# A change to a kernel

A Trainium2 kernel in Tile for eight cores. Each change is traced through the code before it is run; then its result is given, and at the end why.

## The inputs

From the reference program:

~~~python
kernel_name = 'mk_hybrid_d1_jaxref_r8_30f164'
~~~

The reference program's inputs, by name, type and shape, before any split over the cores:

~~~text
L0_attn_a_x: bfloat16 [8, 256, 128]
L0_attn_a_Qw: bfloat16 [128, 128]
L0_attn_a_Kw: bfloat16 [128, 128]
L0_attn_a_Vw: bfloat16 [128, 128]
L0_attn_b_W_DQ: bfloat16 [64, 8]
L0_attn_b_W_UQ: bfloat16 [8, 64]
L0_attn_b_W_DKV: bfloat16 [128, 8]
L0_attn_b_W_UKV: bfloat16 [16, 128]
L0_attn_b_W_QR: bfloat16 [64, 8]
L0_attn_b_W_KR: bfloat16 [64, 8]
L0_attn_b_W_O: bfloat16 [8, 8]
L0_attn_b_q_norm_w: bfloat16 [8]
L0_attn_b_k_norm_w: bfloat16 [8]
L0_ffn_ln1_g: bfloat16 [128]
L0_ffn_ln1_b: bfloat16 [128]
L0_ffn_ln2_g: bfloat16 [128]
L0_ffn_ln2_b: bfloat16 [128]
L0_ffn_wq: bfloat16 [128, 128]
L0_ffn_bq: bfloat16 [128]
L0_ffn_wk: bfloat16 [128, 128]
L0_ffn_bk: bfloat16 [128]
L0_ffn_wv: bfloat16 [128, 128]
L0_ffn_bv: bfloat16 [128]
L0_ffn_wo: bfloat16 [128, 128]
L0_ffn_bo: bfloat16 [128]
L0_ffn_gate_w: bfloat16 [128, 8]
L0_ffn_gate_b: bfloat16 [8]
L0_ffn_w1: bfloat16 [8, 128, 512]
L0_ffn_b1: bfloat16 [8, 512]
L0_ffn_w2: bfloat16 [8, 512, 128]
L0_ffn_b2: bfloat16 [8, 128]
~~~

## The kernel

This version passes the check below.

~~~python
from contextlib import nullcontext
import concourse.tile as tile
from concourse import bass, mybir
F32 = mybir.dt.float32
BF16 = mybir.dt.bfloat16
I32 = mybir.dt.int32
ALU = mybir.AluOpType
ACT = mybir.ActivationFunctionType
AX = mybir.AxisListType
EPS = 1e-5
WARM = (6, 16)
AHEAD = 3
POOL_MASKS = ((2, 3), (0, 1))
FIRST = "c"
BUSY_START = 32
ACT_LN = (1, 0, 1, 0)
HELD = 1
BUSY_A = (0, 0)
BUSY_B = 2
BUSY_0 = 24
BUSY_F = 16
BUSY_H = 0
SPLIT = 6
BUSY_X = 14
DVE_EXPERTS = ((), ())
L_MIN, L_MAX = 1e-30, 1e30
def input_shard_spec():
    return {"L0_attn_a_x": (("core_a", "core_b", "hbm"), None, None)}
def kernel(tc, ins, outs):
    nc = tc.nc
    out = outs[0]
    I = {k.replace("L0_", ""): v for k, v in ins.items()}
    V, S, G, T = nc.vector, nc.scalar, nc.gpsimd, nc.tensor
    with (
        tc.tile_pool(name="const", bufs=1) as cp,
        tc.tile_pool(name="work", bufs=2) as wp,
        tc.tile_pool(name="psB", bufs=4, space=bass.MemoryType.PSUM) as pB,
        tc.tile_pool(name="psY", bufs=2, space=bass.MemoryType.PSUM) as pY,
        tc.tile_pool(name="pss", bufs=1, space=bass.MemoryType.PSUM) as pss,
    ):
        def ct(shape, name, dt=BF16):
            return cp.tile(shape, dt, name=name)
        def wt(shape, name, dt=F32, bufs=None):
            return wp.tile(shape, dt, name=name, tag=name, bufs=bufs)
        def ps_small(t, name, dt=F32):
            return pss.tile([128, 512 if dt == F32 else 1024], dt, name=name, tag="sm%d" % t)
        def ps_y(name):
            return pY.tile([128, 512], F32, name=name, tag="y")
        def ps_big(name):
            return pB.tile([128, 512], F32, name=name, tag="B")
        def row(ap):
            return ap.rearrange("(a f) -> a f", a=1)
        def col(ap):
            return ap.rearrange("(f a) -> f a", a=1)
        blk = tc.block(schedule_with_timeline_sim=True)
        blk.__enter__()
        ones = ct([128, 128], "ones")
        V.memset(ones[:], 1.0)
        ident = ct([128, 128], "ident")
        G.affine_select(out=ident[:], in_=ones[:], pattern=[[1, 128]], compare_op=ALU.is_equal, fill=0.0, base=0, channel_multiplier=-1)
        tri = ct([128, 128], "tri")
        G.affine_select(out=tri[:], in_=ones[:], pattern=[[1, 128]], compare_op=ALU.is_ge, fill=0.0, base=0, channel_multiplier=-1)
        mhalf = ct([128, 1], "mhalf", F32)
        V.memset(mhalf[:], -0.5)
        zer = ct([128, 128], "zer")
        V.memset(zer[:], 0.0)
        bpad = ct([128, 392], "bpad")
        V.memset(bpad[:], 0.0)
        b2 = ct([128, 128], "b2")
        ohp = [ct([128, 128], "ohp%d" % t) for t in range(2)]
        sp, aq = nc.sync, nc.scalar
        xin = ct([128, 2, 128], "xin")
        sp.dma_start(out=xin[:], in_=I["attn_a_x"][0].rearrange("(j p) f -> p j f", p=128))
        qkvw = [ct([128, 128], "aw%d" % i) for i in range(3)]
        for i, n in enumerate(["Qw", "Kw", "Vw"]):
            (aq, sp, aq)[i].dma_start(out=qkvw[i][:], in_=I["attn_a_" + n][:, :])
        colb = ct([128, 4], "colb")
        def load_cols(ns):
            for i, n in ns:
                sp.dma_start(out=colb[:, i:i + 1], in_=col(I["ffn_" + n]))
        w1 = ct([128, 8, 512], "w1")
        def load_w1(hh):
            sp.dma_start(out=w1[:, 4 * hh:4 * hh + 4, :], in_=I["ffn_w1"][4 * hh:4 * hh + 4].rearrange("e h f -> h e f"))
        load_cols([(2, "ln2_g"), (3, "ln2_b")])
        load_w1(0)
        load_cols([(0, "ln1_g"), (1, "ln1_b")])
        fqkv = ct([128, 384], "fqkv")
        for i, n in enumerate(["wq", "wk", "wv"]):
            sp.dma_start(out=fqkv[:, i * 128:(i + 1) * 128], in_=I["ffn_" + n][:, :])
        load_w1(1)
        for i, n in enumerate(["bq", "bk", "bv"]):
            sp.dma_start(out=bpad[0:1, i * 128:(i + 1) * 128], in_=row(I["ffn_" + n]))
        bo_bc = ct([128, 128], "bo_bc")
        sp.dma_start(out=bo_bc[:], in_=row(I["ffn_bo"]).to_broadcast([128, 128]))
        small = {}
        for n, shape, src in [
            ("wdq", [64, 8], I["attn_b_W_DQ"][:, :]), ("wuq", [8, 64], I["attn_b_W_UQ"][:, :]),
            ("wdkv", [128, 8], I["attn_b_W_DKV"][:, :]), ("wuk", [8, 128], I["attn_b_W_UKV"][0:8, :]),
            ("wuv", [8, 128], I["attn_b_W_UKV"][8:16, :]), ("wqr", [64, 8], I["attn_b_W_QR"][:, :]),
            ("wkr", [64, 8], I["attn_b_W_KR"][:, :]), ("wob", [8, 8], I["attn_b_W_O"][:, :]),
        ]:
            small[n] = ct(shape, n)
            sp.dma_start(out=small[n][:], in_=src)
        nrm = ct([2, 8], "nrm")
        sp.dma_start(out=nrm[0:1, :], in_=row(I["attn_b_q_norm_w"]))
        sp.dma_start(out=nrm[1:2, :], in_=row(I["attn_b_k_norm_w"]))
        fwo = ct([128, 128], "fwo")
        sp.dma_start(out=fwo[:], in_=I["ffn_wo"][:, :])
        gw = ct([128, 8], "gw")
        sp.dma_start(out=gw[:], in_=I["ffn_gate_w"][:, :])
        sp.dma_start(out=bpad[0:1, 384:392], in_=row(I["ffn_gate_b"]))
        lsv = ct([128, 98], "lsv", F32)
        marks = {}
        def stats(x, t):
            st = wt([128, 6], "st%d" % t)
            mv = wt([128, 2], "mv%d" % t)
            V.bn_stats(out=st[:], in_=x)
            marks["aggr"] = V.bn_aggr(out=mv[:], in_=st[:]).ins
            return mv
        def rstd(mv, eps, t, act=False):
            if act:
                ln = wt([128, 1], "ln%d" % t)
                S.activation(out=ln[:], in_=mv[:, 1:2], func=ACT.Ln, bias=eps)
                r = wt([128, 1], "r%d" % t, bufs=4)
                marks["ln"] = S.activation(out=r[:], in_=ln[:], func=ACT.Exp, scale=-0.5).ins
                return r
            u = wt([128, 1], "u%d" % t, bufs=4)
            marks["u"] = V.tensor_scalar(out=u[:], in0=mv[:, 1:2], scalar1=eps, scalar2=None, op0=ALU.add).ins
            r = wt([128, 1], "r%d" % t, bufs=4)
            marks["pow"] = G.tensor_tensor(out=r[:], in0=u[:], in1=mhalf[:], op=ALU.pow).ins
            return r
        def center_scale(dst, x, mv, r):
            marks["h"] = V.tensor_scalar(out=dst, in0=x, scalar1=mv[:, 0:1], scalar2=r[:], op0=ALU.subtract, op1=ALU.mult).ins
        def norm1(x, name, t, act):
            mv = stats(x, t)
            h = wt([128, 128], name + str(t), BF16)
            center_scale(h[:], x, mv, rstd(mv, EPS, t, act))
            return h
        def transpose_to(t, dst, h):
            p = ps_small(t, "pT", BF16)
            mark = T.transpose(p[:, 0:128], h, ident[:]).ins
            marks["hT"] = V.tensor_copy(dst, p[:, 0:128]).ins
            return mark
        def safe_PT(t, pt_of, q, ks, scale, causal):
            n = 128 * len(ks)
            s = ps_big("ssafe")
            for i, kk in enumerate(ks):
                T.matmul(s[:, i * 128:(i + 1) * 128], q, kk, start=True, stop=True)
            sb = wt([128, 256], "ssb")
            V.tensor_copy(sb[:, 0:n], s[:, 0:n])
            if causal:
                V.tensor_add(sb[:, n - 128:n], sb[:, n - 128:n], trineg[:])
            m = wt([128, 1], "msafe")
            V.tensor_reduce(out=m[:], in_=sb[:, 0:n], axis=AX.X, op=ALU.max)
            nm = wt([128, 1], "nmsafe")
            V.tensor_scalar(out=nm[:], in0=m[:], scalar1=-scale, scalar2=None, op0=ALU.mult)
            P = wt([128, 256], "Psafe", BF16)
            S.activation(out=P[:, 0:n], in_=sb[:, 0:n], func=ACT.Exp, scale=scale, bias=nm[:])
            for i in range(len(ks)):
                transpose_to(t, pt_of(i), P[:, i * 128:(i + 1) * 128])
        def keep_busy(n, rhs):
            if n:
                p = ps_big("busy")
                for _ in range(n):
                    T.matmul(p[:, 0:128], zer[:], rhs, start=True, stop=True)
        def attn_a(x, safe):
            Va, QK, res = [], [], []
            sc = float(128 ** -0.5)
            for t in range(2):
                h = norm1(x[t], "ha", t, ACT_LN[0])
                hT = wt([128, 128], "hTa", BF16)
                transpose_to(t, hT[:], h[:])
                marks["ha"] = marks["hT"]
                qp = ps_big("qp")
                for i in range(2):
                    T.matmul(qp[:, i * 128:(i + 1) * 128], qkvw[i][:], hT[:], start=True, stop=True)
                T.matmul(qp[:, 256:384], hT[:], qkvw[2][:], start=True, stop=True)
                keep_busy(0 if safe else BUSY_A[0], hT[:])
                qk = wt([128, 2, 128], "QKa", BF16)
                S.copy(qk[:], qp[:, 0:256].rearrange("p (i f) -> p i f", i=2))
                va = wt([128, 129], "Va", BF16)
                G.memset(va[:, 128:129], 1.0)
                V.tensor_copy(va[:, 0:128], qp[:, 256:384])
                Va.append(va)
                QK.append(qk)
                n = 128 * (t + 1)
                PT = wt([128, 256], "PTa", BF16)
                if safe:
                    safe_PT(t, lambda i: PT[:, i * 128:(i + 1) * 128], qk[:, 0, :], [QK[k][:, 1, :] for k in range(t + 1)], sc, True)
                else:
                    s = ps_small(t, "sa")
                    for k in range(t + 1):
                        marks["sa"] = T.matmul(s[:, k * 128:(k + 1) * 128], QK[k][:, 1, :], qk[:, 0, :], start=True, stop=True).ins
                    keep_busy(BUSY_A[1], qk[:, 1, :])
                    marks["PTa"] = S.activation(out=PT[:, 0:n], in_=s[:, 0:n], func=ACT.Exp, scale=sc).ins
                    V.tensor_mul(PT[:, n - 128:n], PT[:, n - 128:n], tri[:])
                o = ps_y("oa")
                for k in range(t + 1):
                    T.matmul(o[:, 0:129], PT[:, k * 128:(k + 1) * 128], Va[k][:], start=(k == 0), stop=(k == t))
                x1 = wt([128, 128], "x1", bufs=4)
                l = lsv[:, t:t + 1]
                V.reciprocal(l, o[:, 128:129])
                if t:
                    n0 = fnorm(res[0], 0, ACT_LN[1])
                    marks["n0"] = marks["h"]
                    marks["hT0"] = marks["hT"]
                with tc.issue_after(marks["u"]) if t else nullcontext():
                    V.scalar_tensor_tensor(out=x1[:], in0=o[:, 0:128], scalar=l, in1=x[t], op0=ALU.mult, op1=ALU.add)
                res.append(x1[:])
            return res, n0
        class Heads:
            def __init__(self, st, causal, slot, safe, t, o=None):
                self.st, self.causal, self.slot, self.safe = st, causal, slot, safe
                self.banks = [list(range(i, 16, 4)) for i in range(4)]
                self.shift = 0.0 if causal else -40.0
                self.PT = wt([128, 2, 16, 128], "PT%d" % t, BF16)
                o = ps_y("o") if o is None else o
                T.matmul(o[:, 0:144], zer[:], mx4[:, 0:2, 0:72], start=True, stop=False, skip_group_check=True)
                self.o = o
                self.ov = o[:, 0:144].rearrange("p (h d) -> p h d", d=9)
                self.left = 0
            def blocks(self, todo, hold=None):
                PT = self.PT
                prev = None
                far = len(todo) > 4
                for slot, st, diag, b in todo:
                    s = ps_big("s")
                    if hold is not None and prev is not None and (self.causal or b >= 2):
                        with tc.issue_after(marks["bd"] if self.causal and b >= HELD else hold):
                            self.st["scores"](s, b, st)
                    else:
                        self.st["scores"](s, b, st)
                    d = PT[:, slot, 4 * b:4 * b + 4, :]
                    src = s[:].rearrange("p (j w) -> p j w", w=128)
                    with tc.issue_after(marks["rb" if b >= HELD else "sq"]) if hold is not None and self.causal else nullcontext():
                        marks["exp"] = S.activation(out=d, in_=src, func=ACT.Exp, scale=float(8 ** -0.5), bias=self.shift).ins
                    if diag:
                        if b in POOL_MASKS[far]:
                            G.affine_select(out=d, in_=d, pattern=[[0, 4], [1, 128]], compare_op=ALU.is_ge, fill=0.0, base=0, channel_multiplier=-1)
                        else:
                            with tc.issue_after(marks["u0"]) if far else nullcontext():
                                V.tensor_mul(d, d, tri[:].unsqueeze(1).to_broadcast([128, 4, 128]))
                    if prev is not None:
                        self.pv(*prev)
                        if not self.causal:
                            self.idle(BUSY_H)
                        elif far and prev[0]:
                            self.idle(BUSY_B)
                    prev = slot, (b,), st["V1"]
                self.pv(*prev)
            def idle(self, n):
                for _ in range(n):
                    T.matmul(self.o[:, 0:128], zer[:], mx4[:, 0, :], start=False, stop=False, skip_group_check=True)
            def safe_blocks(self, sts):
                for b, hs in enumerate(self.banks):
                    for i, h in enumerate(hs):
                        safe_PT(0, lambda k: self.PT[:, k, 4 * b + i, :], self.st["q"](h), [st["k"](h) for st in sts], float(8 ** -0.5), self.causal)
                for k, st in enumerate(sts):
                    self.pv(k, range(4), st["V1"])
            def pv(self, slot, bs, V1):
                for b in bs:
                    for i, h in enumerate(self.banks[b]):
                        T.matmul(self.ov[:, h, :], self.PT[:, slot, 4 * b + i, :], V1[:, h, :], start=False, stop=False, skip_group_check=True)
            def divided(self, dst):
                ov = self.ov
                l = lsv[:, self.slot:self.slot + 16]
                V.reciprocal(l, ov[:, :, 8])
                V.tensor_tensor(out=dst, in0=ov[:, :, 0:8], in1=l.unsqueeze(2).to_broadcast([128, 16, 8]), op=ALU.mult)
        def v1_of(p, t):
            v1 = wt([128, 16, 9], "v1%d" % t, BF16)
            G.memset(v1[:, :, 8:9], 1.0)
            V.tensor_copy(v1[:, :, 0:8], p.rearrange("p (h d) -> p h d", d=8))
            return v1
        hc = [[ct([128, 128], "hc%d%d" % (i, t)) for t in range(2)] for i in range(2)]
        for a in hc:
            for t_ in a:
                G.memset(t_[:, 0:1], 1.0)
        def masked_q(Q, t):
            Qm = wt([128, 4, 128], "Qm%d" % t, BF16)
            V.tensor_mul(Qm[:], Q.unsqueeze(1).to_broadcast([128, 4, 128]), mxg[:])
            return Qm
        def masked_k(K, t, Km=None, between=None):
            made = 0 if Km is None else 1
            Km = wt([128, 4, 128], "Km%d" % t, BF16) if Km is None else Km
            for js in (slice(0, 1), slice(1, 4))[made:]:
                n = js.stop - js.start
                marks["Km"] = V.tensor_mul(Km[:, js, :], K.unsqueeze(1).to_broadcast([128, n, 128]), mx4[:, js, :]).ins
                if js.start == 0:
                    marks["Km0"] = marks["Km"]
                    if between is not None:
                        between()
            return Km
        def masked_by_act(p, name, m, n=4):
            d = wt([128, 4, 128], name, BF16)
            for i in range(n):
                marks["K"] = S.activation(out=d[:, i, :], in_=p, func=ACT.Identity, scale=m[:, i:i + 1]).ins
            return d
        def masked(Qm, Km):
            def scores(s, b, keys):
                for g in range(4):
                    marks["s"] = T.matmul(s[:, g * 128:(g + 1) * 128], keys["k"](b), Qm[:, g, :], start=True, stop=True).ins
            return (lambda h: Qm[:, h // 4, :]), (lambda h: Km[:, h % 4, :]), scores
        def fnorm(x, t, act=False, late=None):
            mv = stats(x, t)
            r0 = rstd(mv, EPS * EPS / (1.0 + EPS), t, act)
            marks["pow%d" % t] = marks["pow"]
            hn = hc[0][t]
            with tc.issue_after(late) if late is not None else nullcontext():
                center_scale(hn[:, 1:128], x[:, 1:128], mv, r0)
            hT = wt([128, 128], "hT%d" % t, BF16)
            marks["pT"] = transpose_to(t, hT[:], hn[:])
            return mv, hT
        def fprep(x, t, C, on_act="", busy=0, act=False, normed=None, defer=False, between=None):
            st = {"x": x}
            mv, hT = normed or fnorm(x, t, act)
            def rest():
                r1 = rstd(mv, EPS, t)
                z = wt([128, 128], "z%d" % t)
                G.tensor_scalar(out=z[:], in0=x, scalar1=mv[:, 0:1], scalar2=r1[:], op0=ALU.subtract, op1=ALU.mult)
                zb = wt([128, 128], "zb%d" % t)
                G.tensor_tensor(out=zb[:], in0=z[:], in1=bo_bc[:], op=ALU.add)
                st["zb"] = zb
            if defer:
                st["rest"] = rest
            else:
                rest()
            qk = ps_small(t, "qk")
            W = C["Wqkv"]
            T.matmul(qk[:, 128:256], W[:, 128:256], hT[:], start=True, stop=True)
            T.matmul(qk[:, 0:128], W[:, 0:128], hT[:], start=True, stop=True)
            T.matmul(qk[:, 256:384], hT[:], W[:, 256:384], start=True, stop=True)
            keep_busy(busy, hT[:])
            def q_part():
                if "q" in on_act:
                    return masked_by_act(qk[:, 0:128], "Qm%d" % t, mgf)
                Q = wt([128, 128], "Q%d" % t, BF16)
                V.tensor_copy(Q[:], qk[:, 0:128])
                return masked_q(Q[:], t)
            def k_part():
                if "k" in on_act:
                    return masked_by_act(qk[:, 128:256], "Km%d" % t, m4f)
                if "d" in on_act:
                    return masked_k(qk[:, 128:256], t)
                Km = masked_by_act(qk[:, 128:256], "Km%d" % t, m4f, 1) if "1" in on_act else None
                K = wt([128, 128], "K%d" % t, BF16)
                marks["K"] = V.tensor_copy(K[:], qk[:, 128:256]).ins
                return masked_k(K[:], t, Km)
            if "c" in on_act:
                QK = wt([128, 2, 128], "QK%d" % t, BF16)
                S.copy(QK[:], qk[:, 0:256].rearrange("p (i f) -> p i f", i=2))
                Qm = masked_q(QK[:, 0, :], t)
                Km = masked_k(QK[:, 1, :], t, None, between)
            elif t:
                Km = k_part()
                Qm = q_part()
            else:
                Qm = q_part()
                Km = k_part()
            st["q"], st["k"], st["scores"] = masked(Qm, Km)
            st["V1"] = v1_of(qk[:, 256:384], t)
            return st
        def fheads(sts, slot, safe, C, setup=None, hold=None):
            ps = []
            for t in range(2):
                hd = Heads(sts[t], False, slot + 16 * t, safe, t)
                if safe:
                    hd.safe_blocks(sts)
                else:
                    for k in range(2):
                        hd.blocks([(k, sts[k], False, b) for b in range(4)], hold if not t and not k else None)
                if t and setup is not None:
                    setup()
                ps.append(fpost(sts[t], hd, t, C))
            return ps
        def fpost(st, hd, t, C):
            x = st["x"]
            on = wt([128, 16, 8], "on%d" % t, BF16)
            hd.divided(on[:])
            oT = wt([128, 128], "oT%d" % t, BF16)
            transpose_to(t, oT[:], on[:].rearrange("p h d -> p (h d)"))
            ap = ps_small(t, "ap")
            T.matmul(ap[:, 0:128], oT[:], fwo[:], start=True, stop=True)
            x2 = wt([128, 128], "x2%d" % t)
            V.tensor_add(x2[:], ap[:, 0:128], st["zb"][:])
            mv = stats(x2[:], t)
            h2 = hc[1][t]
            center_scale(h2[:, 1:128], x2[:, 1:128], mv, rstd(mv, EPS, t))
            acc = wt([128, 128], "acc0%d" % t)
            G.tensor_tensor(out=acc[:], in0=x, in1=x2[:], op=ALU.add)
            h2T = wt([128, 128], "h2T%d" % t, BF16)
            transpose_to(t, h2T[:], h2[:])
            lg = ps_small(t, "lg")
            T.matmul(lg[:, 0:8], h2T[:], C["gwh"][:], start=True, stop=False)
            T.matmul(lg[:, 0:8], h2T[:], C["gwl"][:], start=False, stop=True)
            mx = wt([128, 1], "mx%d" % t)
            V.tensor_reduce(out=mx[:], in_=lg[:, 0:8], axis=AX.X, op=ALU.max)
            eq = wt([128, 8], "eq%d" % t)
            V.scalar_tensor_tensor(out=eq[:], in0=lg[:, 0:8], scalar=mx[:], in1=wgt[:], op0=ALU.is_ge, op1=ALU.mult)
            mx2 = wt([128, 1], "mx2%d" % t)
            V.tensor_reduce(out=mx2[:], in_=eq[:], axis=AX.X, op=ALU.max)
            oh = wt([128, 8], "oh%d" % t)
            V.tensor_scalar(out=oh[:], in0=eq[:], scalar1=mx2[:], scalar2=None, op0=ALU.is_equal)
            G.tensor_scalar(out=ohp[t][:, 0:8], in0=eq[:], scalar1=mx2[:], scalar2=None, op0=ALU.is_equal)
            return h2T, oh, acc, oT, lg
        def moe(t, st, C, dst, warm=0, spare=True):
            h2T, oh, acc, oT, lg = st
            w1s = C["w1s"]
            groups = ((0, 1, 2), (3, 4), (5, 6), (7,)) if t else ((0, 1, 2), (3, 4, 5), (6, 7))
            small_y = {5: t, 6: t, 7: 1 - t} if spare else {}
            in_big = (5, 7) if t and not spare else ()
            mids, ys, sums = {}, {}, [acc]
            def first(ex):
                for exs in groups:
                    if ex == exs[0]:
                        y = ps_small(small_y[ex], "y6") if ex in small_y else ps_big("yb") if ex in in_big else ps_y("y")
                        for i, e in enumerate(exs):
                            ys[e] = y[:, i * 128:(i + 1) * 128]
                mp = ps_big("mp")
                mid = mids[ex] = wt([128, 512], "mid", BF16, bufs=6)
                for c in range(4):
                    T.matmul(mp[:, c * 128:(c + 1) * 128], w1s[:, ex, c, :], h2T[:], start=True, stop=True)
                if ex in DVE_EXPERTS[t]:
                    V.tensor_scalar(out=mid[:], in0=mp[:], scalar1=0.0, scalar2=None, op0=ALU.max)
                else:
                    S.activation(out=mid[:], in_=mp[:], func=ACT.Relu)
            for ex in range(AHEAD):
                first(ex)
                if ex == 0:
                    for _ in range(warm):
                        T.matmul(ys[0], zer[:], oT[:], start=True, stop=True)
            T.matmul(lg[:, 128:256], ohp[t][:], ident[:], start=True, stop=True)
            ohT = wt([128, 128], "ohT%d" % t, BF16)
            S.copy(ohT[:], lg[:, 128:256])
            T.matmul(lg[:, 256:384], ohT[:], b2[:], start=True, stop=True)
            bias = wt([128, 128], "bias%d" % t)
            V.tensor_copy(bias[:], lg[:, 256:384])
            for ex in range(8):
                if ex + AHEAD < 8:
                    first(ex + AHEAD)
                for c in range(4):
                    T.matmul(ys[ex], mids[ex][:, c * 128:(c + 1) * 128], w2[:, ex, c, :], start=(c == 0), stop=(c == 3))
                for exs in groups:
                    if ex == exs[-1]:
                        for e in exs:
                            if e == 7:
                                m = wt([128, 128], "accm")
                                V.tensor_add(m[:], sums[0][:], sums[1][:])
                                V.scalar_tensor_tensor(out=dst, in0=ys[e], scalar=oh[:, e:e + 1], in1=m[:], op0=ALU.mult, op1=ALU.add)
                                continue
                            nacc = wt([128, 128], "acc", bufs=4)
                            if e == 1:
                                V.scalar_tensor_tensor(out=nacc[:], in0=ys[e], scalar=oh[:, e:e + 1], in1=bias[:], op0=ALU.mult, op1=ALU.add)
                                sums.append(nacc)
                            else:
                                V.scalar_tensor_tensor(out=nacc[:], in0=ys[e], scalar=oh[:, e:e + 1], in1=sums[e % 2][:], op0=ALU.mult, op1=ALU.add)
                                sums[e % 2] = nacc
        def bnorm(x, t):
            h = norm1(x, "hb", t, ACT_LN[2] and t == 1)
            hT = wt([128, 128], "hTb%d" % t, BF16)
            transpose_to(t, hT[:], h[:])
            return hT
        def bprep(x, hT, t, B):
            qk = ps_small(t, "qkb")
            T.matmul(qk[:, 0:128], B["q"][:], hT[:], start=True, stop=True)
            marks["qkb"] = T.matmul(qk[:, 128:256], B["k"][:], hT[:], start=True, stop=True).ins
            o = ps_y("o")
            gv = o[:, 144:400]
            T.matmul(gv[:, 0:128], B["g"][:], hT[:], start=True, stop=True)
            T.matmul(gv[:, 128:256], hT[:], B["v"][:], start=True, stop=True)
            sq = wt([128, 256], "sq%d" % t, BF16)
            marks["sq"] = S.activation(out=sq[:], in_=qk[:, 0:256], func=ACT.Square).ins
            marks["bd"] = T.matmul(qk[:, 256:512], bd[:].rearrange("p h d -> p (h d)"), sq[:], start=True, stop=True).ins
            keep_busy((BUSY_0, 0)[t], hT[:])
            rs = {}
            order = (("k", slice(384, 512)), ("q", slice(256, 384)))
            for n, c in order[::-1] if t else order:
                lr = wt([128, 128], "lr%d" % t + n)
                S.activation(out=lr[:], in_=qk[:, c], func=ACT.Ln, scale=0.125, bias=1.1920929e-07)
                rs[n] = wt([128, 128], "rb%d" % t + n)
                marks["rb"] = S.activation(out=rs[n][:], in_=lr[:], func=ACT.Exp, scale=-0.5).ins
            Kn = wt([128, 128], "Kn%d" % t)
            Q = wt([128, 128], "Qb%d" % t, BF16)
            def scaled(n, dst, c, w):
                V.scalar_tensor_tensor(out=dst[:], in0=qk[:, c], scalar=B["nw"][:, w:w + 1], in1=rs[n][:], op0=ALU.mult, op1=ALU.mult)
            both = (("k", Kn, slice(128, 256), 1), ("q", Q, slice(0, 128), 0))
            Ke = wt([128, 128], "Ke%d" % t, BF16)
            if t:
                scaled(*both[1])
                Qm = masked_q(Q[:], t)
                scaled(*both[0])
                V.tensor_add(Ke[:], gv[:, 0:128], Kn[:])
            else:
                with tc.issue_after(marks["aggr"]):
                    scaled(*both[0])
                    scaled(*both[1])
                with tc.issue_after(marks["h"]):
                    V.tensor_add(Ke[:], gv[:, 0:128], Kn[:])
                    Qm = masked_q(Q[:], t)
            q, k, scores = masked(Qm, masked_k(Ke[:], t))
            v1 = v1_of(gv[:, 128:256], t)
            return {"x": x, "o": o, "V1": v1, "q": q, "k": k, "scores": scores}
        def bheads(sts, t, slot, safe):
            hd = Heads(sts[t], True, slot + 16 * t, safe, t, sts[t]["o"])
            if safe:
                hd.safe_blocks(sts[:t + 1])
            else:
                todo = [(t, sts[t], True, b) for b in range(4)]
                if t:
                    far = [(0, sts[0], False, b) for b in range(4)]
                    todo = far[:2] + todo + far[2:]
                hd.blocks(todo, None if t else marks["qkb"])
            tmp = wt([128, 16, 8], "tmpb%d" % t)
            hd.divided(tmp[:])
            x1 = wt([128, 128], "x1%d" % t, bufs=4)
            V.tensor_add(x1[:], tmp[:].rearrange("p h d -> p (h d)"), sts[t]["x"])
            return x1[:]
        bd0 = ct([128, 16, 8], "bd0")
        bd = ct([128, 16, 8], "bd")
        msk4 = ct([128, 4], "msk4")
        mx4 = ct([128, 4, 128], "mx4")
        mg0 = ct([128, 4], "mg0")
        mskg = ct([128, 4], "mskg")
        m4f = ct([128, 4], "m4f", F32)
        mgf = ct([128, 4], "mgf", F32)
        mxg = ct([128, 4, 128], "mxg")
        wgt = ct([128, 8], "wgt", F32)
        w2 = ct([128, 8, 4, 128], "w2")
        def load_late():
            G.memset(b2[:], 0.0)
            for a in ohp:
                G.memset(a[:], 0.0)
            sp.dma_start(out=b2[0:8, :], in_=I["ffn_b2"][:, :])
            for hh in range(2):
                sp.dma_start(out=w2[:, 4 * hh:4 * hh + 4], in_=I["ffn_w2"][4 * hh:4 * hh + 4].rearrange("e (c f) h -> f e c h", c=4))
        def setup_masks():
            G.affine_select(out=bd0[:], in_=ones[:].rearrange("p (h d) -> p h d", d=8), pattern=[[-8, 16], [0, 8]], compare_op=ALU.is_ge, fill=0.0, base=0, channel_multiplier=1)
            G.affine_select(out=bd[:], in_=bd0[:], pattern=[[8, 16], [0, 8]], compare_op=ALU.is_ge, fill=0.0, base=7, channel_multiplier=-1)
            with nc.allow_low_precision("sums of zeros and one one"):
                V.tensor_reduce(out=msk4[:], in_=bd[:, :, 0].rearrange("p (g j) -> p j g", j=4), axis=AX.X, op=ALU.add)
            G.affine_select(out=mg0[:], in_=ones[:, 0:4], pattern=[[-32, 4]], compare_op=ALU.is_ge, fill=0.0, base=0, channel_multiplier=1)
            G.affine_select(out=mskg[:], in_=mg0[:], pattern=[[32, 4]], compare_op=ALU.is_ge, fill=0.0, base=31, channel_multiplier=-1)
            V.tensor_copy(m4f[:], msk4[:])
            V.tensor_copy(mgf[:], mskg[:])
            with tc.issue_after(marks["ln"]) if "ln" in marks else nullcontext():
                S.copy(mxg[:], mskg[:].unsqueeze(2).to_broadcast([128, 4, 128]))
                S.copy(mx4[:], msk4[:].unsqueeze(2).to_broadcast([128, 4, 128]))
            G.iota(wgt[:], pattern=[[-1, 8]], base=8, channel_multiplier=0, allow_small_or_imprecise_dtypes=True)
        def fold(i, name, E, scale=1.0):
            cols = ct([128, 2], name + "c", F32)
            E.tensor_scalar(out=cols[:], in0=colb[:, i:i + 2], scalar1=scale, scalar2=None, op0=ALU.mult)
            A = ct([128, 128], name)
            E.tensor_scalar(out=A[:], in0=ident[:], scalar1=cols[:, 0:1], scalar2=None, op0=ALU.mult)
            E.tensor_scalar(out=A[0:1, 1:128], in0=ones[0:1, 1:128], scalar1=cols[0:1, 0:1], scalar2=-1.0, op0=ALU.mult, op1=ALU.mult)
            E.tensor_copy(A[:, 0:1], colb[:, i + 1:i + 2])
            return A
        def setup_ffn(C):
            A = fold(0, "A1", G, (1.0 + EPS) ** -0.5)
            p = ps_big("fq")
            T.matmul(p[:, 0:384], A[:], fqkv[:], start=True, stop=True)
            W = ct([128, 384], "Wqkv")
            C["Wqkv"] = W
            def add():
                with tc.issue_after(marks["n0"]):
                    V.tensor_add(W[:], p[:, 0:384], bpad[:, 0:384])
            return add
        def setup_gate(C):
            A = C["A2"]
            p = ps_small(1, "gwp")
            T.matmul(p[:, 0:8], A[:], gw[:], start=True, stop=True)
            g32 = ct([128, 8], "g32", F32)
            V.tensor_add(g32[:], p[:, 0:8], bpad[:, 384:392])
            C["gwh"] = ct([128, 8], "gwh")
            V.tensor_copy(C["gwh"][:], g32[:])
            C["gwl"] = ct([128, 8], "gwl")
            V.tensor_sub(C["gwl"][:], g32[:], C["gwh"][:])
        def setup_w1(C, exs, pe="sa", act="PTa"):
            A = C["A2"]
            if "w1s" not in C:
                C["w1s"] = ct([128, 8, 4, 128], "w1s")
            for ex in exs:
                p = ps_big("w1p")
                with tc.issue_after(marks[pe]):
                    for c in range(4):
                        marks["w1p"] = T.matmul(p[:, c * 128:(c + 1) * 128], A[:], w1[:, ex, c * 128:(c + 1) * 128], start=True, stop=True).ins
                with tc.issue_after(marks[act]):
                    S.copy(C["w1s"][:, ex], p[:].rearrange("p (c f) -> p c f", c=4))
        def add_b1(C, es):
            G.dma_start(out=C["w1s"][0:1, es], in_=I["ffn_b1"][es].rearrange("(a e) (c f) -> a e c f", a=1, c=4), accum_op=ALU.add)
        def setup_b():
            def rep16(src, K, name):
                t = ct([K, 16, 8], name)
                V.tensor_copy(t[:], src.unsqueeze(1).to_broadcast([K, 16, 8]))
                return t[:].rearrange("p h d -> p (h d)")
            s = small
            tps = ps_small(1, "tps", BF16)
            T.transpose(tps[0:64, 0:8], s["wuq"][:], ident[0:8, 0:8])
            T.transpose(tps[:, 16:24], s["wuk"][:], ident[0:8, 0:8])
            T.transpose(tps[0:8, 32:40], s["wob"][:], ident[0:8, 0:8])
            T.transpose(tps[0:8, 48:50], nrm[:], ident[0:2, 0:2])
            wuqT = rep16(tps[0:64, 0:8], 64, "wuqT")
            wukT = rep16(tps[:, 16:24], 128, "wukT")
            woT = ct([8, 8], "woT")
            V.tensor_copy(woT[:], tps[0:8, 32:40])
            nrmT = ct([8, 2], "nrmT")
            V.tensor_copy(nrmT[:], tps[0:8, 48:50])
            ups = ps_small(1, "ups")
            T.matmul(ups[:, 0:8], s["wuv"][:], woT[:], start=True, stop=True)
            seli = rep16(ident[0:8, 0:8], 8, "seli")
            T.matmul(ups[:, 16:18], seli, nrmT[:], start=True, stop=True)
            nw = ct([128, 2], "nw", F32)
            V.tensor_copy(nw[:], ups[:, 16:18])
            urep = rep16(ups[:, 0:8], 128, "urep")
            wdkvr = rep16(s["wdkv"][:], 128, "wdkvr")
            maps = {"q": (rep16(s["wdq"][:], 64, "wdqr"), wuqT), "k": (wdkvr, wukT), "v": (wdkvr, urep),
                    "g": (rep16(s["wkr"][:], 64, "wkrr"), rep16(s["wqr"][:], 64, "wqrr"))}
            return nw, maps
        def setup_maps(nw, maps):
            p = ps_y("p_BD")
            cols = {n: slice(i * 128, i * 128 + 128) for i, n in enumerate(maps)}
            with tc.issue_after(marks["s"]):
                for n, (lhsT, rhs) in maps.items():
                    T.matmul(p[:, cols[n]], lhsT, rhs, start=True, stop=True)
            res = {"nw": nw}
            for i, n in enumerate(maps):
                res[n] = ct([128, 128], "BD" + n)
                with tc.issue_after(marks["u"]):
                    V.tensor_mul(res[n][:], p[:, cols[n]], bd[:].rearrange("p h d -> p (h d)"))
            return res
        mine = [ct([128, 128], "mine%d" % t) for t in range(2)]
        trineg = ct([128, 128], "trineg", F32)
        C, B = {}, {}
        xs = [xin[:, t, :] for t in range(2)]
        dsts = [m[:] for m in mine]
        def xo():
            return wt([128, 128], "xo", bufs=2)[:]
        def body(safe):
            keep_busy(0 if safe else BUSY_START, ones[:])
            x, n0 = attn_a(xs, safe)
            if not safe:
                setup_masks()
                with tc.issue_after(marks["ha"]):
                    C["A2"] = fold(2, "A2", V)
                setup_w1(C, range(4))
                with tc.issue_after(marks["w1p"]):
                    add_w = setup_ffn(C)
                load_late()
            if not safe:
                add_w()
                setup_w1(C, range(4, SPLIT))
            n1 = []
            st = [fprep(x[0], 0, C, FIRST, 0 if safe else BUSY_X, normed=n0, defer=True,
                        between=lambda: n1.extend(fnorm(x[1], 1, ACT_LN[1], marks["Km0"])))]
            st.append(fprep(x[1], 1, C, "", normed=n1))
            with tc.issue_after(marks["pow"]):
                st[0]["rest"]()
            if not safe:
                with tc.issue_after(marks["pow1"]):
                    add_b1(C, slice(0, SPLIT))
                kmark = marks["K"]
            if not safe:
                with tc.issue_after(kmark):
                    late = setup_b()
                    setup_gate(C)
            def setup_rest():
                setup_w1(C, range(SPLIT, 8), "s", "exp")
                add_b1(C, slice(SPLIT, 8))
            ps = fheads(st, 2, safe, C, None if safe else setup_rest)
            if not safe:
                B.update(setup_maps(*late))
            y = [xo(), xo()]
            moe(0, ps[0], C, y[0], WARM[0])
            hT = [bnorm(y[0], 0)]
            moe(1, ps[1], C, y[1], spare=False)
            hT.append(bnorm(y[1], 1))
            sb = [bprep(y[t], hT[t], t, B) for t in range(2)]
            x0 = bheads(sb, 0, 34, safe)
            n0 = fnorm(x0, 0)
            marks["u0"] = marks["u"]
            x1 = bheads(sb, 1, 34, safe)
            st = [fprep(x1, 1, C, "d", 0, ACT_LN[3])]
            marks["pT1"] = marks["pT"]
            st.insert(0, fprep(x0, 0, C, "qk", 0 if safe else BUSY_F, False, n0))
            ps = fheads(st, 66, safe, C, None, marks["pT1"])
            moe(0, ps[0], C, dsts[0], WARM[1])
            if not safe:
                flag()
            moe(1, ps[1], C, dsts[1])
        flag_i = ct([1, 1], "flag_i", I32)
        def flag():
            a = wt([128, 98], "fl_a")
            G.tensor_scalar(out=a[:], in0=lsv[:], scalar1=L_MIN, scalar2=None, op0=ALU.is_ge)
            b = wt([128, 98], "fl_b")
            G.tensor_scalar(out=b[:], in0=lsv[:], scalar1=L_MAX, scalar2=None, op0=ALU.is_le)
            G.tensor_tensor(out=b[:], in0=b[:], in1=a[:], op=ALU.mult)
            c = wt([128, 1], "fl_c", BF16)
            V.tensor_reduce(out=c[:], in_=b[:], axis=AX.X, op=ALU.min)
            p = ps_small(0, "fl_p")
            T.matmul(p[0:1, 0:1], c[:], ones[:, 0:1], start=True, stop=True)
            V.tensor_copy(flag_i[:], p[0:1, 0:1])
        S.preload_act_table_set("natural_log_exp_and_others")
        body(False)
        blk.__exit__(None, None, None)
        good = nc.values_load(flag_i[0:1, 0:1], min_val=0, max_val=128, engines=ENGS)
        with tc.If(good < 128, preferred_fallthrough_block=False):
            V.tensor_scalar(out=trineg[:], in0=ones[:], scalar1=0.0, scalar2=None, op0=ALU.mult)
            G.affine_select(out=trineg[:], in_=trineg[:], pattern=[[-1, 128]], compare_op=ALU.is_ge, fill=-1e38, base=0, channel_multiplier=1)
            body(True)
        every = ct([128, 8, 256], "every")
        parts = [every[64 * t:64 * t + 64] for t in range(2)]
        with tc.collective(replica_groups=[list(range(8))], shared_outs=[every[:]], sems=2) as cc:
            for t in range(2):
                cc.remote_dma_broadcast_einops(
                    parts[t].rearrange("q r (s f) -> q r s f", s=2), mine[t].rearrange_multi_partition("(q s) f -> q s f", s=2),
                    remote_sem=cc.sems[t], repeat="R q s f -> S q R s f",
                )
            for t in range(2):
                cc.wait_inc(cc.sems[t], 16, acquire=[parts[t]])
        view = out.rearrange("r (t q s) f -> t q r (s f)", t=2, s=2)
        for t, q in enumerate((nc.sync, nc.scalar)):
            q.dma_start(out=view[t], in_=parts[t])
E_ = mybir.EngineType
ENGS = [E_.PE, E_.Activation, E_.DVE, E_.Pool]
~~~

## The check

Each version is built for the chip and then run in the instruction-level simulator with its race detector on. The run must end, and the outputs must be finite and agree with the reference within bounds. A version can fail by a data race, a semaphore race, a deadlock, NaN or inf, wrong values, a read of memory that it has not written, or a refusal by the build. The simulator fills memory that was never written with NaN and refuses most reads of bytes that still belong to an earlier tile. Tile gives a tile its slot at its first write; tiles of one tag take their slots in the order in which the code first writes them, while other ready work may be reordered; a deadlock over slots is found when the kernel is built. The race detector takes semaphore waits and drains, with what follows from them, as order. Queue order serves between TensorE's matmuls and transposes, except in the row-tile case below; on another engine it does not order a compute instruction's write after an earlier compute instruction's read, whatever the distance. It also counts as data races, when nothing orders them, two engines on one PSUM bank and 32-partition quadrant, reads included; two matmuls from different row tiles of one tiling mode into one bank and quadrant; and two Pool instructions in which different Q7 cores both read or both write the same 16 partitions, the cores being counted from each operand's start partition. A wait on an engine's compute instruction covers its earlier compute instructions. Most reads of SBUF or PSUM bytes last written under another tensor's name are refused, padding included.

## Change 1, to the kernel above

~~~diff
--- before.py
+++ after.py
@@ -433,7 +433,8 @@
             S.copy(ohT[:], lg[:, 128:256])
             T.matmul(lg[:, 256:384], ohT[:], b2[:], start=True, stop=True)
             bias = wt([128, 128], "bias%d" % t)
-            V.tensor_copy(bias[:], lg[:, 256:384])
+            with tc.issue_after(marks["u"]):
+                V.tensor_copy(bias[:], lg[:, 256:384])
             for ex in range(8):
                 if ex + AHEAD < 8:
                     first(ex + AHEAD)
~~~

### Trace

1. There is one hunk, in `moe`. `V.tensor_copy(bias[:], lg[:, 256:384])` now sits under `with tc.issue_after(marks["u"])`. It touches the order of one DVE instruction, the PSUM tile `lg` (tag `sm0` or `sm1`, one slot each) and the SBUF tile `bias0`/`bias1` (two slots each). Shapes, indices and operands are unchanged.

2. Does the edge apply, and to what? `issue_after` adds a NoSync edge to its mark from instructions that the block traces on the mark's engine. `marks["u"]` is set by `V.tensor_scalar(out=u[:], ...)`, a DVE instruction, and the copy is also on DVE. The engines match, so each copy must be issued after that `u`. RAW and slot tracking on `lg` and `bias` are computed from accesses as before, so the edge can add order but remove none.

3. Which `u` is current at each call? `rstd` writes the key only when `act` is false.
   - First `moe(0, ...)`: `fheads` has just traced `fpost` for t=0 and then t=1, each with `rstd(mv, EPS, t)`. The mark is the `u` of `fpost` t=1.
   - First `moe(1, ..., spare=False)`: `bnorm(y[0], 0)` came between. There `ACT_LN[2] and t == 1` is False, so the mark is that norm's `u`, which depends on `y[0]`, the end of `moe(0)`.
   - Final `moe(0)` and `moe(1)`: the mark is the second `fheads`' `fpost` t=1. `flag` sets no mark.
   
   The key exists every time, and the instruction is always traced before the copy.

4. Does `body(True)` pick up a mark from outside its `If`? Its `fheads` runs `fpost` before `moe`, resetting the key inside the branch. The second call again gets it from `bnorm(y[0], 0)`. No edge crosses the branch.

5. Can the first `moe(1)` edge close a cycle? Its copy now follows stats and `u` on `y[0]`, hence the last `V.scalar_tensor_tensor(out=dst, ...)` of `moe(0)`. Does anything in `moe(0)` or `bnorm` 0 need `bias1`? `moe(0)` reads `bias0`, `acc00`, `oh0` and its own `ys`. `bnorm` 0 reads `y[0]` and uses `sm0`. None reads `bias1`, so the data edges form no cycle.

6. Could a slot close the cycle? `lg` of t=1 occupies `sm1` until its copy is done.
   - In the first `moe(0)`, `small_y` is {5: 0, 6: 0, 7: 1}, but a tile is requested only at `exs[0]`: 0, 3 and 6. Expert 6 takes `sm0`; 7 shares that tile, and `sm1` is never requested.
   - In `bnorm` 0, `transpose_to` takes `sm0`, freed once `moe(0)`'s y6 is consumed.
   - The next `sm1` user is `bnorm(y[1], 1)`, traced after the copy.

7. What about shared tags `y`, `B`, `mid` and `acc`? `moe(1)` can run its first experts on PE and ACT early, filling `mid` (6), `y` (2) and `B` (4), while its DVE sums wait. Tiles of one tag are first written in code order, so every `moe(0)` tile precedes these in its tag. A held `moe(1)` tile blocks only later code such as the `o` of `bprep`. The edge thus costs overlap only.

8. The final pair: `moe(0)` puts y6 in `sm0` after its own copy; `flag` takes `sm0` next. `moe(1)` puts expert 5 in `sm1` after its own copy releases `lg`, and expert 7 in `sm0` after `fl_p`. All run forward in code order, with the edge pointing to an older `fpost`.

9. Does delay expose a PSUM conflict? PE writes `lg[:, 256:384]`, and DVE reads it later; the next PE write to that bank belongs to a new tile and waits for the release, which depends on all accessors. Values are unchanged: `bias` is still read at e == 1 by data dependency.

10. Weighing: the riskiest spot is the first `moe(1)` copy waiting on `bnorm` 0 while holding `sm1`. It is closed by `transpose_to(t, ...)` with t=0 using `sm0` and by the group heads 0, 3, 6. Every edge runs from older to newer code. The forecast is a pass, with a small remainder for scheduling surprises.

Verdict before the run: it passes the check (chance of passing: 94 in 100).

### Result

The version deadlocked.

~~~text
concourse.bass_interp.DeadlockException: Deadlock detected!
Tile v11_3694 (needed by I-3695, InstMemset from kernel.py::271) is waiting for a slot of tag 'v11' (without tag= or offset=, a tile's tag is its name) of pool 'work' (bufs=2); all of that tag's slots are held by v11_2022, v11_3072.
Tile v10_3719 (needed by I-3720, InstMemset from kernel.py::271) is waiting for a slot of tag 'v10' (without tag= or offset=, a tile's tag is its name) of pool 'work' (bufs=2); all of that tag's slots are held by v10_1998, v10_3041.
Tile Psafe_2424 (needed by I-2425, InstActivation from kernel.py::158) is waiting for a slot of tag 'Psafe' (without tag= or offset=, a tile's tag is its name) of pool 'work' (bufs=2); all of that tag's slots are held by Psafe_2390, Psafe_2407.
Tile ssafe_2517 (needed by I-2518, InstMatmult from kernel.py::148) is waiting for a slot of tag 'B' of pool 'psB' (bufs=4); all of that tag's slots are held by ssafe_2449, ssafe_2466, ssafe_2483, ssafe_2500.
Tile ssb_2452 (needed by I-2453, InstTensorCopy from kernel.py::150) is waiting for a slot of tag 'ssb' (without tag= or offset=, a tile's tag is its name) of pool 'work' (bufs=2); all of that tag's slots are held by ssb_2418, ssb_2435.
Tile pT_2392 (needed by I-2393, InstMatmult from kernel.py::141) is waiting for a slot of tag 'sm0' of pool 'pss' (bufs=1); all of that tag's slots are held by lg_2366.
If the tiles on a line above must be live at the same time, raise bufs= for their tag or give some of them another tag.
Core 0, ins I-2394, InstTensorCopy from kernel.py::142 deadlocked waiting for instruction I-2393, InstMatmult from kernel.py::141 to complete in instruction I-2394
Core 0, ins I-2396, InstMatmult from kernel.py::141 deadlocked waiting for instruction I-2393, InstMatmult from kernel.py::141 to start in instruction I-2396
Core 0, ins I-2397, InstTensorCopy from kernel.py::142 deadlocked waiting for instruction I-2396, InstMatmult from kernel.py::141 to complete in instruction I-2397
[cut]
~~~

## Trying a fix

The `sm0` line says that `pT_2392` waits while `lg_2366` holds the only slot. `safe_blocks` calls `safe_PT(0, ...)` for both values of t, so in `body(True)` the t=1 heads transpose through `sm0`, just after `fpost` of t=0 has written its `lg` there. That `lg` is freed only after the bias copy of `moe(0)`. The added `issue_after(marks["u"])` puts this copy behind the `u` of `fpost` t=1, which needs those heads. That closes the cycle; before, the copy could run early. The `Psafe`, `ssafe` and `ssb` lines are the heads backing up, and the `v10` and `v11` lines likely follow; the message is cut. The later `fheads` has the same cycle. The t=1 heads must leave `sm0` alone. Passing their own t mends both calls and keeps every new edge.

~~~diff
--- before.py
+++ after.py
@@ -211,5 +211,5 @@
         class Heads:
             def __init__(self, st, causal, slot, safe, t, o=None):
-                self.st, self.causal, self.slot, self.safe = st, causal, slot, safe
+                self.st, self.causal, self.slot, self.safe, self.t = st, causal, slot, safe, t
                 self.banks = [list(range(i, 16, 4)) for i in range(4)]
                 self.shift = 0.0 if causal else -40.0
@@ -255,5 +255,5 @@
                 for b, hs in enumerate(self.banks):
                     for i, h in enumerate(hs):
-                        safe_PT(0, lambda k: self.PT[:, k, 4 * b + i, :], self.st["q"](h), [st["k"](h) for st in sts], float(8 ** -0.5), self.causal)
+                        safe_PT(self.t, lambda k: self.PT[:, k, 4 * b + i, :], self.st["q"](h), [st["k"](h) for st in sts], float(8 ** -0.5), self.causal)
                 for k, st in enumerate(sts):
                     self.pv(k, range(4), st["V1"])
~~~

The t=1 heads and `fpost` t=1 now use only `sm1`, so the mark's `u` completes while `lg` of t=0 keeps `sm0`. The earlier `sm1` tiles, `qk` or `qkb` of t=1, are released by their reads before the heads' transposes. No bank is added. In `body(False)` the patch changes nothing, and there no `sm0` tile lies between that `lg` and the mark. The remaining risk is a second cycle or a race in the new order, hidden by the deadlock. Chance of passing: 89 in 100.

The patched version passed the check.

The run confirms, in the simulator and not on a chip, that moving the t=1 heads off `sm0` lets the ordering finish with the new edge kept at each call. It cures the fault and gives up no part of the change. "The t=1 heads must leave `sm0` alone" is too strong: a mark older than those heads would also open the ring. The slot move in `bheads` was not tested by itself.

## Why change 1 failed

The deciding rule is that a slot is released only after all accessors of its tile have run. It comes from the tool's documentation; the message shows only that the slot was still held. Before the change, the `bias` copy needed only its matmuls and `ohT`, all fed by `fpost` of t=0. It could therefore be issued ahead of the t=1 heads, though the code traces it after them, and free the slot.

On a chip. The build stops while the instructions are being ordered, so no program exists and nothing reaches a chip.

The trace in hindsight. Step 4 examined `body(True)` only for whether the mark was set inside the `If`, and stopped at "No edge crosses the branch." No step visited `safe_blocks`, whose `safe_PT(0, ...)` took `sm0` even when t=1; the patched version passes `self.t` there.

Step 6 listed the slot users around the first `moe(1)` alone; the first `moe(0)`, whose copy releases `lg` of t=0, was never given the same list. Step 3 had found its mark, "the `u` of `fpost` t=1", so asking what that `u` needs in the safe pass would have met `sm0`.

Step 10's "Every edge runs from older to newer code" was taken as proof of no cycle. It does not prove that, because a tile traced earlier can wait for an instruction traced later, here the `bias` copy, to release its slot. Step 7's "A held `moe(1)` tile blocks only later code" is sound for the first `moe(1)`, because the `u` of `bnorm` 0 is older than every tile it names, but it says nothing of `moe(0)`. Its conclusion, "The edge thus costs overlap only", is false for the change as a whole, since the edge in `moe(0)` costs a deadlock. Step 8 did not look at the safe heads that come before the final pair. Step 10 also named the wrong spot as the riskiest: the first `moe(1)` copy closes no ring, and the first `moe(0)` copy does. The mark values and group heads in steps 3, 6 and 8 recount correctly.

To carry over. When an order edge is added to any accessor of a tile, list the requests for its tag traced between the tile and that accessor that cannot get a slot until the tile is released, in each arm of the kernel. In a one-slot tag that is every one of them. Check that the edge's source needs none of them, directly or through other instructions.
